# Vector-engine edge setup: how each group's window base is derived before the count build

A Trainium2 kernel in raw Bass, reviewed for correctness before it was run.

## The reference

~~~python
import numpy as np
import jax
import jax.numpy as jnp
def _softmax(x, axis=-1):
    return jax.nn.softmax(x, axis=axis)
def _gelu(x):
    return jax.nn.gelu(x, approximate=True)
def _silu(x):
    return jax.nn.silu(x)
def _sigmoid(x):
    return jax.nn.sigmoid(x)
def _layernorm(x, axis=-1, eps=1e-05):
    m = jnp.mean(x, axis=axis, keepdims=True)
    v = jnp.var(x, axis=axis, keepdims=True)
    return (x - m) / jnp.sqrt(v + eps)
def _scatter_add(tgt, idx, src, axis=0):
    return tgt.at[idx].add(src)
def _segment_sum(src, seg, n):
    return jax.ops.segment_sum(src, seg, n)
kernel_name = 'mk_gnn_resnorm_d2_gnn_r32_e4babc'
def setup_inputs(seed: int=0):
    np.random.seed(seed)
    _w = jnp.asarray
    def _rec_inputs():
        import jax
        import jax.numpy as jnp
        _gk = jax.random.key(seed)
        x = -0.0003713 + 1 * jax.random.normal(jax.random.fold_in(_gk, 1), (3125, 128), jnp.float32)
        _s = jax.random.randint(jax.random.fold_in(_gk, 2), (25000,), 0, 3125, jnp.int32)
        _d = jax.random.randint(jax.random.fold_in(_gk, 3), (25000,), 0, 3125, jnp.int32)
        _loop = jnp.arange(3125, dtype=jnp.int32)
        src = jnp.concatenate([_s, _d, _loop])
        dst = jnp.concatenate([_d, _s, _loop])
        _o = jnp.argsort(dst, stable=True)
        src = src[_o]
        dst = dst[_o]
        edge_type_64 = jax.random.randint(jax.random.fold_in(_gk, 12), (53125,), 0, 64, jnp.int32)
        return (x, src, dst, edge_type_64)
    x, src, dst, edge_type_64 = _rec_inputs()
    def _L0_gnn_setup():
        import jax, jax.numpy as jnp
        import numpy as np
        N_NODES = 3125
        N_EDGES = 18750
        HIDDEN = 128
        NUM_REL = 64
        key = jax.random.key(seed)
        ks = jax.random.split(key, 8)
        node_states = jax.random.normal(ks[0], (N_NODES, HIDDEN), dtype=jnp.float32)
        edge_index = jax.random.randint(ks[1], (2, N_EDGES), 0, N_NODES, dtype=jnp.int64)
        edge_type_ids = jax.random.randint(ks[2], (N_EDGES,), 0, NUM_REL, dtype=jnp.int64)
        s = 1.0 / np.sqrt(HIDDEN)
        W_self = jax.random.uniform(ks[3], (HIDDEN, HIDDEN), jnp.float32, -s, s)
        b_self = jax.random.uniform(ks[4], (HIDDEN,), jnp.float32, -s, s)
        W_msg = jax.random.uniform(ks[5], (HIDDEN, HIDDEN), jnp.float32, -s, s)
        b_msg = jax.random.uniform(ks[6], (HIDDEN,), jnp.float32, -s, s)
        rel_emb = jax.random.normal(ks[7], (NUM_REL, HIDDEN), dtype=jnp.float32)
        return {'node_states': node_states, 'edge_index': edge_index, 'edge_type_ids': edge_type_ids, 'W_self': W_self, 'b_self': b_self, 'W_msg': W_msg, 'b_msg': b_msg, 'rel_emb': rel_emb}
    _L0_gnn_all = _L0_gnn_setup()
    _L0_gnn_in = {k: v for k, v in _L0_gnn_all.items() if k in ('W_self', 'b_self', 'W_msg', 'b_msg', 'rel_emb')}
    del _L0_gnn_all
    def _L1_gnn_setup():
        import jax, jax.numpy as jnp
        import numpy as np
        N_NODES = 3125
        N_EDGES = 25000
        D = 128
        def segment_mean(vals, seg_ids, num_segments):
            summed = jax.ops.segment_sum(vals, seg_ids, num_segments=num_segments)
            deg = jax.ops.segment_sum(jnp.ones((vals.shape[0],), vals.dtype), seg_ids, num_segments=num_segments)
            return summed / jnp.maximum(deg, 1.0)[:, None]
        def sage_conv(x, src, dst, W_l, W_r, b, num_nodes):
            agg = segment_mean(x[src], dst, num_nodes)
            return agg @ W_l.T + b + x @ W_r.T
        def swish(h):
            return h * jax.nn.sigmoid(h)
        key = jax.random.key(seed)
        ks = jax.random.split(key, 8)
        s = 1.0 / np.sqrt(D)
        return {'x': jax.random.normal(ks[0], (N_NODES, D), jnp.float32), 'edge_index': jax.random.randint(ks[1], (2, N_EDGES), 0, N_NODES, jnp.int64), 'W1_l': jax.random.uniform(ks[2], (D, D), jnp.float32, -s, s), 'W1_r': jax.random.uniform(ks[3], (D, D), jnp.float32, -s, s), 'b1': jnp.zeros((D,), jnp.float32), 'W2_l': jax.random.uniform(ks[4], (D, D), jnp.float32, -s, s), 'W2_r': jax.random.uniform(ks[5], (D, D), jnp.float32, -s, s), 'b2': jnp.zeros((D,), jnp.float32)}
    _L1_gnn_all = _L1_gnn_setup()
    _L1_gnn_in = {k: v for k, v in _L1_gnn_all.items() if k in ('W1_l', 'W1_r', 'b1', 'W2_l', 'W2_r', 'b2')}
    del _L1_gnn_all
    return {'x': x, 'src': src, 'dst': dst, 'edge_type_64': edge_type_64, 'L0_gnn_W_self': _L0_gnn_in['W_self'], 'L0_gnn_b_self': _L0_gnn_in['b_self'], 'L0_gnn_W_msg': _L0_gnn_in['W_msg'], 'L0_gnn_b_msg': _L0_gnn_in['b_msg'], 'L0_gnn_rel_emb': _L0_gnn_in['rel_emb'], 'L1_gnn_W1_l': _L1_gnn_in['W1_l'], 'L1_gnn_W1_r': _L1_gnn_in['W1_r'], 'L1_gnn_b1': _L1_gnn_in['b1'], 'L1_gnn_W2_l': _L1_gnn_in['W2_l'], 'L1_gnn_W2_r': _L1_gnn_in['W2_r'], 'L1_gnn_b2': _L1_gnn_in['b2']}
def reference(x, src, dst, edge_type_64, L0_gnn_W_self, L0_gnn_b_self, L0_gnn_W_msg, L0_gnn_b_msg, L0_gnn_rel_emb, L1_gnn_W1_l, L1_gnn_W1_r, L1_gnn_b1, L1_gnn_W2_l, L1_gnn_W2_r, L1_gnn_b2):
    import jax
    import jax.numpy as jnp
    def _L0_gnn_ref(node_states, edge_index, edge_type_ids, W_self, b_self, W_msg, b_msg, rel_emb):
        import jax, jax.numpy as jnp
        import numpy as np
        N_NODES = 3125
        N_EDGES = 18750
        HIDDEN = 128
        NUM_REL = 64
        src = edge_index[0]
        dst = edge_index[1]
        n_nodes = node_states.shape[0]
        rel_ids = jnp.clip(edge_type_ids, 0, rel_emb.shape[0] - 1)
        rel_vec = rel_emb[rel_ids]
        msg = (node_states[src] + rel_vec) @ W_msg.T + b_msg
        agg = jax.ops.segment_sum(msg, dst, num_segments=n_nodes)
        deg = jax.ops.segment_sum(jnp.ones((dst.shape[0],), node_states.dtype), dst, num_segments=n_nodes)
        agg = agg / jnp.maximum(deg, 1.0)[:, None]
        return node_states @ W_self.T + b_self + agg
    def _L1_gnn_ref(x, edge_index, W1_l, W1_r, b1, W2_l, W2_r, b2):
        import jax, jax.numpy as jnp
        import numpy as np
        N_NODES = 3125
        N_EDGES = 25000
        D = 128
        def segment_mean(vals, seg_ids, num_segments):
            summed = jax.ops.segment_sum(vals, seg_ids, num_segments=num_segments)
            deg = jax.ops.segment_sum(jnp.ones((vals.shape[0],), vals.dtype), seg_ids, num_segments=num_segments)
            return summed / jnp.maximum(deg, 1.0)[:, None]
        def sage_conv(x, src, dst, W_l, W_r, b, num_nodes):
            agg = segment_mean(x[src], dst, num_nodes)
            return agg @ W_l.T + b + x @ W_r.T
        def swish(h):
            return h * jax.nn.sigmoid(h)
        src, dst = (edge_index[0], edge_index[1])
        n = x.shape[0]
        h = sage_conv(x, src, dst, W1_l, W1_r, b1, n)
        h = swish(h)
        out = sage_conv(h, src, dst, W2_l, W2_r, b2, n)
        return out
    edge_index = jnp.stack([src, dst])
    x = _layernorm(x + _L0_gnn_ref(x, edge_index, edge_type_64, L0_gnn_W_self, L0_gnn_b_self, L0_gnn_W_msg, L0_gnn_b_msg, L0_gnn_rel_emb), axis=-1)
    x = _layernorm(x + _L1_gnn_ref(x, edge_index, L1_gnn_W1_l, L1_gnn_W1_r, L1_gnn_b1, L1_gnn_W2_l, L1_gnn_W2_r, L1_gnn_b2), axis=-1)
    return x
_drawn_inputs = setup_inputs
def setup_inputs(seed=0):
    import zlib
    import numpy as np
    out = dict(_drawn_inputs(seed))
    spreads = {'L1_gnn_b1': (0.0, 0.1), 'L1_gnn_b2': (0.0, 0.1)}
    factors = {}
    for name, (base, spread) in spreads.items():
        noise = np.random.default_rng([zlib.crc32(name.encode()), seed]).standard_normal(out[name].shape)
        drawn = base * np.exp(spread * noise) if base else spread * noise
        out[name] = jnp.asarray(drawn.astype(out[name].dtype))
    for name, factor in factors.items():
        out[name] = (out[name] * factor).astype(out[name].dtype)
    return out
~~~

## The kernel before

This version passed the check below.

Parts that the change does not touch are left out, as marked.

~~~python
from contextlib import ExitStack
import numpy as np
import concourse.bass as bass
from concourse import mybir
ALU = mybir.AluOpType
ACT = mybir.ActivationFunctionType
AX = mybir.AxisListType
F32 = mybir.dt.float32
F16 = mybir.dt.float16
I32 = mybir.dt.int32
U32 = mybir.dt.uint32
DVE = mybir.EngineType.DVE
P = 128
N = 3125
D = 128
E = 53125
RELATIONS = 64
TILES = 416
FULL_TILES = E // P
GROUP = 2
GROUPS = TILES // GROUP
DEPTH = 2
WINDOW = 24
BLOCKS = (N + P - 1) // P
ROWS = BLOCKS + 1
HALF = ROWS // 2
COMBINED = BLOCKS * WINDOW
WIDTH = 3152
CHUNK = 512
CHUNKS = (N + CHUNK - 1) // CHUNK
LAST = N - CHUNK * (CHUNKS - 1)
SUB = CHUNK // P
SPLIT = 2048.0
EARLY = 5
PERIOD = 34
LEAD = 40
PER_STEP = 2
STEPS = (ROWS - 2) // PER_STEP
EARLY_DONE = STEPS * DEPTH
MOST_EDGES = 2048.0
MOST_VALUE = 60000.0
PEAKS = 3 + 2 * CHUNKS
EPS = 1e-5
NO_NODE = 4096
WEIGHTS = ("w_msg", "w_self", "w1_l", "w1_r", "w2_l", "w2_r")
assert LEAD + PERIOD * (EARLY - 1) + EARLY_DONE < GROUPS - DEPTH and ROWS % 2 == 0
assert WIDTH >= N - 1 + WINDOW and HALF * WINDOW <= 512 and LAST <= P and CHUNKS == 7
def gnn_program(nc, x, src_t, dst_t, type_t, first_dst, rel_emb, w_msg, w_self, w1_l, w1_r,
                w2_l, w2_r, b_self, b_msg, b1, b2, x1_dram, h_dram, rdeg_dram, sum_dram, out):
    with ExitStack() as ctx:
        def sb(name, shape, dtype=F32):
            return ctx.enter_context(nc.sbuf_tensor(name, shape, dtype))
        def sem(name):
            return ctx.enter_context(nc.semaphore(name))
        A = sb("counts", [P, ROWS, WIDTH], F16)
# ... lines 56 to 61 left out
        WORK = 7480
# ... lines 63 to 71 left out
        PADDED = TILES + 2 * GROUP
# ... lines 73 to 77 left out
        fetched = flat.rearrange("p (g t) -> p g t", g=DEPTH)
        base_i, at = view(at, GROUPS, I32)
        hot, at = view(at, DEPTH * GROUP * COMBINED, F16)
        M = hot.rearrange("p (g t c) -> p g t c", g=DEPTH, t=GROUP)
        hot, at = view(at, DEPTH * GROUP * P, F16)
        LOW = hot.rearrange("p (g t c) -> p g t c", g=DEPTH, t=GROUP)
        hot, at = view(at, DEPTH * GROUP * P, F16)
        TYPE = hot.rearrange("p (g t c) -> p g t c", g=DEPTH, t=GROUP)
        hot, at = view(at, 2 * GROUP * P, F16)
        DIST = hot.rearrange("p (g t c) -> p g t c", g=2, t=GROUP)
        hot, at = view(at, DEPTH * GROUP * WINDOW, F16)
        WIN = hot.rearrange("p (g t c) -> p g t c", g=DEPTH, t=GROUP)
        early_sum, at = view(at, CHUNK)
        build_end = at
        STAGED = 20
# ... lines 93 to 99 left out
        type_i, at = staged(at, TILES)
        first_i, at = staged(at, GROUPS)
        block_i, at = staged(at, TILES)
        low_i, at = staged(at, TILES)
        off_middle = stage[:, at:at + TILES]
        floors = stage[:, at + TILES:at + TILES + GROUPS]
        at = 0
        second, at = view(at, BLOCKS * 2 * D, F16)
# ... lines 108 to 131 left out
        ps = ctx.enter_context(nc.psum_tensor("ps", [P, 8, 512], F32))
        DEG, DENSE, TURN = 4, 5, 7
        EARLY_HI, EARLY_LO = 4, 5
# ... lines 135 to 138 left out
        pads_zero = sem("pads_zero")
        edge_step = sem("edge_step")
        scalars_ready = sem("scalars_ready")
        x_hi = sem("x_hi")
# ... lines 143 to 188 left out
        IN_SLOT = [(CHUNKS + 1) // 2, CHUNKS // 2]
# ... lines 190 to 277 left out
        G_TURN, G_DENSE = slice(0, P), slice(P, P + D)
# ... lines 279 to 435 left out
        def general_vector(dve):
            def general():
                dve.wait_ge(gs_edges, 48)
                nc.vector.tensor_copy(g_dst_f, g_dst)
                nc.vector.tensor_scalar(g_type, g_type, 0, RELATIONS - 1, ALU.max, ALU.min
                                        ).then_inc(gs_lists, 1)
                dve.wait_ge(gs_lists, 1)
                dve.wait_ge(gs_setup, 4)
                sums = ps[:].rearrange("p b c -> p (b c)")[:, 0:N]
                for k in range(4):
# ... lines 446 to 457 left out
                    if k == 0:
                        nc.vector.tensor_scalar(g_rdeg, sums, 1.0, None, ALU.max)
                        nc.vector.tensor_scalar(g_bias_rows[32:33], sums[32:33], 1.0, None,
                                                ALU.min).then_inc(gs_lists, 1)
# ... lines 462 to 513 left out
        def _(sp):
            sp.dma_start(dst_i, dst_t).then_inc(edges_in, 16)
            sp.dma_start(first_i, first_dst.partition_broadcast(P)).then_inc(edges_in, 16)
            sp.dma_start(src_i, src_t).then_inc(edges_in, 16)
            sp.dma_start(type_i, type_t).then_inc(edges_in, 16)
# ... lines 519 to 664 left out
                                                bias=edge_f[:, column(tile + t), 3])
                last.then_inc(a_dist, 1)
                act.wait_ge(a_dist, group + 1)
                nc.scalar.activation(TYPE[:, slot], DIST[:, slot], ACT.Relu, scale=-1.0,
                                     bias=1.0).then_inc(a_hot, 1)
            def group_pair(first, _):
                for j in range(DEPTH):
                    act.wait_ge(added, first + (j + 1))
                    act.wait_ge(a_hot, first + (j + 1))
                    one_hots(first + j, j)
            def early_end(k):
                act.wait_ge(early_done, k + 1)
                act.wait_ge(early_free, k + 1)
                nc.scalar.activation(early_sum, ps[:, EARLY_LO], ACT.Copy, scale=1.0 / SPLIT
                                     ).then_inc(early_scaled, 1)
            act.sem_inc(a_hot, 2)
            build(group_pair, early_end=early_end, eng=act)
            act.wait_ge(added, GROUPS + 2)
            for layer in range(3):
                to_table = (table1, table0, None)[layer]
                def lead(half, slot, nodes, layer=layer):
                    q = position(layer, half, slot)
                    if layer or 2 * half + slot >= EARLY:
                        act.wait_ge(agg_done, aggregated(layer, half, slot) + 1)
                        act.wait_ge(dense_done, q - 1)
                        act.wait_ge(lo_ready, q - 1 if layer < 2 else 2 * CHUNKS)
                        nc.scalar.activation(mean_T[:, slot, 0:nodes],
                                             ps[:, 2 * slot + 1, 0:nodes], ACT.Copy,
                                             scale=1.0 / SPLIT).then_inc(lo_scaled, 1)
                    act.wait_ge(turned, q + 1)
                    free(act, dense_done, q)
                    nc.scalar.copy(own_T[:, 0:nodes], ps[:, TURN, 0:nodes]
                                   ).then_inc(own_T_ready, 1)
                def post(half, slot, nodes, layer=layer, to_table=to_table):
                    q = position(layer, half, slot)
                    part = LAST if nodes == LAST else P
                    count = 1 if nodes == LAST else SUB
                    scratch = mean_T[:, slot].rearrange("p (t d) -> p t d", t=SUB)
                    if layer == 1:
                        act.wait_ge(dense_done, q + 1)
                        nc.scalar.activation(rows(scratch, nodes),
                                             dense_rows(DENSE + slot, nodes), ACT.Sigmoid
                                             ).then_inc(sigmoid_done, 1)
                    else:
                        act.wait_ge(ln_step, ln_steps(layer, half, slot) + 2)
                        free(act, rows_ready, q)
                        nc.scalar.activation(std[0:part, 0:count], moments[0:part, 0:count, 1],
                                             ACT.Sqrt, bias=eps_col[0:part]
                                             ).then_inc(std_ready, 1)
                    if layer < 2:
                        act.wait_ge(rows_ready, q + 1)
                        nc.scalar.activation(table_rows(to_table, half, slot, nodes, 0),
                                             rows(own[:, slot], nodes), ACT.Copy
                                             ).then_inc(hi_ready, 1)
                        act.wait_ge(rest_ready, q + 1)
                        nc.scalar.activation(table_rows(to_table, half, slot, nodes, 1),
                                             rows(scratch, nodes), ACT.Copy, scale=SPLIT
                                             ).then_inc(lo_ready, 1)
                lead_and_post(act, layer, lead, post)
            general_scalar(act)
        @block.tensor
        def _(pe):
            def count(group, slot):
                pe.wait_ge(v_hot, group + 1)
                pe.wait_ge(p_hot, group + 2)
                pe.wait_ge(a_hot, group + 3)
                pe.wait_ge(added, group + 1)
                cut = HALF * WINDOW
                low, high = 2 * slot, 2 * slot + 1
                for t in range(GROUP):
                    first = t == 0
                    nc.tensor.matmul(ps[:, low, 0:cut], LOW[:, slot, t], M[:, slot, t, 0:cut],
                                     start=first, stop=not first, skip_group_check=True)
                    nc.tensor.matmul(ps[:, high, 0:COMBINED - cut], LOW[:, slot, t],
                                     M[:, slot, t, cut:COMBINED],
                                     start=first, stop=not first, skip_group_check=True)
                    last = nc.tensor.matmul(ps[:, high, COMBINED - cut:cut],
                                            TYPE[:, slot, t], WIN[:, slot, t],
                                            start=False, stop=not first, skip_group_check=True)
                last.then_inc(counted, 1)
            def multiply(b, chunk_at):
                edge = isinstance(b, int)
                for part, bank in ((0, EARLY_HI), (1, EARLY_LO)):
                    block_at = b if edge else bass.ds(b, 1)
                    stationary = table0[:, block_at, part, :]
                    moving = A[:, block_at, chunk_at]
                    if not edge:
                        stationary, moving = stationary.squeeze(1), moving.squeeze(1)
                    last = nc.tensor.matmul(ps[:, bank, :], stationary, moving,
                                            start=edge and b == 0, stop=edge and b > 0,
                                            skip_group_check=True)
                return last
            def early_start(k):
                pe.wait_ge(early_summed, k + 1)
                multiply(0, columns_of(k))
            def early_end(k):
                multiply(ROWS - 1, columns_of(k)).then_inc(early_done, 1)
            def columns_of(k):
                return bass.ds(k * CHUNK, CHUNK) if not isinstance(k, int) else slice(
                    k * CHUNK, (k + 1) * CHUNK)
            def group_pair(first, early_block):
                for j in range(DEPTH):
                    count(first + j, j)
                    if early_block:
                        early_block(j)
            pe.wait_ge(x_lo, 1)
            build(group_pair, early_start, lambda k, b: multiply(b, columns_of(k)), early_end,
                  eng=pe)
            pe.wait_ge(added, GROUPS + 2)
            pe.wait_ge(early_summed, EARLY + 1)
            pe.wait_ge(constants, 8)
            pe.wait_ge(weights_in, 16 * 10)
            def aggregate(layer, half, slot, nodes):
                table = (table0, table1, table0)[layer]
                blocks = ROWS if layer == 0 else BLOCKS
                at = nodes_at(half, slot, nodes)
                for part in range(2):
                    for b in range(blocks):
                        last = nc.tensor.matmul(ps[:, 2 * slot + part, 0:nodes],
                                                table[:, b, part, :], A[:, b, at],
                                                start=b == 0, stop=b == blocks - 1)
                last.then_inc(agg_done, 1)
            for chunk in range(EARLY, CHUNKS):
                aggregate(0, chunk // 2, chunk % 2, CHUNK if chunk < CHUNKS - 1 else LAST)
            pe.wait_ge(work_zeroed, 1)
            for layer in range(3):
                if layer:
                    pe.wait_ge(lo_ready, layer * CHUNKS)
                def lead(half, slot, nodes, layer=layer):
                    q = position(layer, half, slot)
                    if layer:
                        pe.wait_ge(summed, aggregated(layer, half, slot) - 1)
                        aggregate(layer, half, slot, nodes)
                    else:
                        free(pe, rdeg_ready, q)
                        nc.tensor.matmul(ps[:, DEG, 0:nodes], ones_h[:],
                                         A[:, BLOCKS, nodes_at(half, slot, nodes)],
                                         start=True, stop=True).then_inc(deg_done, 1)
                def turn(half, slot, nodes, layer=layer):
                    pe.wait_ge(own_loaded[slot], before(layer, half, slot) * 16 + 16)
                    free(pe, own_T_ready, position(layer, half, slot))
                    for t in range(1 if nodes == LAST else SUB):
                        size = min(P, nodes)
                        last = nc.tensor.transpose(ps[:, TURN, t * P:t * P + size],
                                                   own[0:size, slot, t, :],
                                                   ident[0:size, 0:size])
                    last.then_inc(turned, 1)
                def post(half, slot, nodes, layer=layer):
                    q = position(layer, half, slot)
                    pe.wait_ge(mean_ready, q + 1)
                    pe.wait_ge(own_T_ready, q + 1)
                    pe.wait_ge(y_ready, q + 1)
                    keep = 33 if layer == 0 else 1
                    for t in range(1 if nodes == LAST else SUB):
                        size = min(P, nodes)
                        at = slice(t * P, t * P + size)
                        to = ps[0:size, DENSE + slot, t * D:(t + 1) * D]
                        nc.tensor.matmul(to, mean_T[:, slot, at], weights[:, 2 * layer, :],
                                         start=True, stop=False)
                        nc.tensor.matmul(to, own_T[:, at], weights[:, 2 * layer + 1, :],
                                         start=False, stop=False)
                        last = nc.tensor.matmul(to, bias_rows[0:keep, at],
                                                bias[0:keep, layer, :],
                                                start=False, stop=True)
                    last.then_inc(dense_done, 1)
                if layer == 2:
                    pe.wait_ge(any_ready, 1)
                    nc.tensor.matmul(ps[0:1, DEG, 0:1], any_over, ones_col,
                                     start=True, stop=True).then_inc(over_counted, 1)
                lead_and_post(pe, layer, lead, post, turn)
            general_tensor(pe)
        @block.vector
        def _(dve):
            nc.vector.memset(stage_x[:, BLOCKS - 1:ROWS, :], 0.0).then_inc(pads_zero, 1)
            nc.vector.memset(edge_f[:, TILES:PADDED, :], -1.0)
            nc.vector.memset(peaks, 0.0)
            nc.vector.memset(limits[:, 0:1], (WINDOW - 1) / 2)
            nc.vector.memset(limits[:, 1:2], 0.0)
            nc.vector.memset(limits[:, 2:3], MOST_VALUE)
            nc.vector.memset(limits[:, 3:3 + CHUNKS], MOST_EDGES - 1)
            nc.vector.memset(limits[:, 3 + CHUNKS:PEAKS], MOST_VALUE)
            nc.vector.memset(off_middle[:, FULL_TILES:TILES], 0.0)
            nc.vector.memset(floors[:, 0:LEAD - 1], -1.0)
            for k in range(EARLY):
                end = LEAD - 1 + (k + 1) * PERIOD if k < EARLY - 1 else GROUPS
                nc.vector.memset(floors[:, LEAD - 1 + k * PERIOD:end], float(CHUNK * (k + 1)))
            nc.vector.memset(spare, 0.0).then_inc(edge_step, 1)
            for b in range(13, STAGED):
                nc.vector.memset(A[:, b, :].bitcast(U32), 0).then_inc(zeroed, 1)
            dve.wait_ge(edges_in, 64)
            nc.vector.tensor_scalar(low_i, src_i, P - 1, None, ALU.bitwise_and
                                    ).then_inc(edge_step, 1)
            nc.vector.tensor_scalar(block_i, src_i, P.bit_length() - 1, None,
                                    ALU.arith_shift_right).then_inc(edge_step, 1)
            nc.vector.tensor_tensor(offset_f.rearrange("p (g t) -> p g t", t=GROUP),
                                    dst_i.rearrange("p (g t) -> p g t", t=GROUP),
                                    first_i.unsqueeze(2).to_broadcast([P, GROUPS, GROUP]),
                                    ALU.subtract).then_inc(edge_step, 1)
            nc.vector.tensor_scalar(type_f, type_i, 0, RELATIONS - 1, ALU.max, ALU.min
                                    ).then_inc(edge_step, 1)
            nc.vector.tensor_copy(base_i, first_i).then_inc(edge_step, 1)
            dve.wait_ge(edge_step, 6)
            nc.vector.tensor_copy(low_f[:, 0:TILES], low_i).then_inc(edge_step, 1)
            nc.vector.scalar_tensor_tensor(combined_f, block_i, float(WINDOW), offset_f,
                                           ALU.mult, ALU.add).then_inc(edge_step, 1)
            middle = -(WINDOW - 1) / 2
            nc.vector.tensor_scalar(off_middle[:, 0:FULL_TILES], offset_f[:, 0:FULL_TILES],
                                    middle, None, ALU.add).then_inc(edge_step, 1)
            rest = E - FULL_TILES * P
            nc.vector.tensor_scalar(off_middle[0:rest, FULL_TILES:TILES],
                                    offset_f[0:rest, FULL_TILES:TILES],
                                    middle, None, ALU.add).then_inc(edge_step, 1)
            nc.vector.tensor_tensor(floors, floors, first_i, ALU.subtract
                                    ).then_inc(edge_step, 1)
            dve.wait_ge(edge_step, 11)
            nc.vector.tensor_reduce(peaks[:, 0:1], off_middle, AX.X, ALU.max,
                                    apply_absolute_value=True)
            nc.vector.tensor_reduce(peaks[:, 1:2], floors, AX.X, ALU.max
                                    ).then_inc(edge_step, 1)
            dve.wait_ge(edge_step, 12)
            dve.wait_ge(constants, 8)
            nc.vector.engine_nop().then_inc(scalars_ready, 1)
            dve.wait_ge(x_in, 48)
            nc.vector.tensor_reduce(peaks[:, 2:3], stage_x, AX.XY, ALU.max,
                                    apply_absolute_value=True).then_inc(edge_step, 1)
            dve.wait_ge(edge_step, 13)
            dve.wait_ge(x_hi, 1)
            nc.vector.tensor_tensor(stage_x, stage_x, table0[:, :, 0, :], ALU.subtract
                                    ).then_inc(x_rest, 1)
            dve.wait_ge(x_lo, 1)
            for b in (20, 21):
                nc.vector.memset(A[:, b, :].bitcast(U32), 0).then_inc(zeroed, 1)
            def one_hots(group, slot):
                tile = group * GROUP
                nc.vector.tensor_tensor(
                    WIN[:, slot],
                    iota_p[:, 0:WINDOW].unsqueeze(1).to_broadcast([P, GROUP, WINDOW]),
                    edge_f[:, columns(tile), 2:3].to_broadcast([P, GROUP, WINDOW]),
                    ALU.is_equal)
                for t in range(GROUP):
                    last = nc.vector.tensor_scalar(M[:, slot, t], iota_c,
                                                   edge_f[:, column(tile + t), 0],
                                                   None, ALU.is_equal)
                last.then_inc(v_hot, 1)
            def add(group, slot, base):
                dve.wait_ge(counted, group + 1)
                dve.wait_ge(added, group + 2)
                window = A[:, :, bass.ds(base, WINDOW)].rearrange("p (a b) w -> p a b w", a=2)
                counts = ps[:, 2 * slot:2 * slot + 2, 0:HALF * WINDOW].rearrange(
                    "p a (b w) -> p a b w", w=WINDOW)
                nc.vector.tensor_tensor(window, counts, window, ALU.add).then_inc(added, 1)
            def group_pair(first, _):
                base = nc.values_load_multi_w_load_instructions(
                    base_i[0:1, bass.ds(first, DEPTH)], engines=[DVE], min_val=0, max_val=N - 1,
                    skip_runtime_bounds_check_because="node numbers are below N")[1]
                for j in range(DEPTH):
                    one_hots(first + (j + 1), (j + 1) % DEPTH)
                    add(first + j, j, base[j])
            def early_end(k):
                dve.wait_ge(early_scaled, k + 1)
                nc.vector.tensor_tensor(early_sum, ps[:, EARLY_HI], early_sum, ALU.add
                                        ).then_inc(early_summed, 1)
            one_hots(0, 0)
            dve.wait_ge(zeroed, ROWS)
            nc.vector.engine_nop().then_inc(added, 2)
            nc.vector.engine_nop().then_inc(early_summed, 1)
            nc.vector.engine_nop().then_inc(early_free, 1)
            nc.vector.engine_nop().then_inc(y_ready, 2)
            build(group_pair, early_end=early_end, eng=dve)
            dve.wait_ge(added, GROUPS + 2)
            dve.wait_ge(early_stored, 16 * EARLY)
            nc.vector.memset(table1[:, BLOCKS - 1], 0.0)
            nc.vector.memset(bias_rows_all, 0.0).then_inc(bias_zero, 1)
            dve.wait_ge(bias_zero, 1)
            nc.vector.memset(bias_rows[0:1, :], 1.0).then_inc(work_zeroed, 1)
            dve.wait_ge(work_zeroed, 1)
            def peak(which, half, slot):
                return column(3 + which * CHUNKS + half * 2 + slot)
            for layer in range(3):
                def lead(half, slot, nodes, layer=layer):
                    q = position(layer, half, slot)
                    if layer == 0:
                        dve.wait_ge(deg_done, q + 1)
                        free(dve, rdeg_stored, q * 16)
                        free(dve, mean_ready, q)
                        nc.vector.tensor_reduce(peaks[:, peak(0, half, slot)],
                                                ps[:, DEG, 0:nodes], AX.X, ALU.max)
                        nc.vector.tensor_scalar(rdeg[:, 0:nodes], ps[:, DEG, 0:nodes], 1.0, None,
                                                ALU.max).then_inc(rdeg_step, 1)
                        free(dve, dense_done, q)
                        nc.vector.tensor_scalar(bias_rows[32:33, 0:nodes],
                                                ps[32:33, DEG, 0:nodes], 1.0, None, ALU.min
                                                ).then_inc(rdeg_step, 1)
                        dve.wait_ge(rdeg_step, q * 2 + 2)
                        nc.vector.reciprocal(rdeg[:, 0:nodes], rdeg[:, 0:nodes]
                                             ).then_inc(rdeg_ready, 1)
                    if layer or 2 * half + slot >= EARLY:
                        a = aggregated(layer, half, slot)
                        dve.wait_ge(lo_scaled, a + 1)
                        nc.vector.tensor_tensor(mean_T[:, slot, 0:nodes],
                                                ps[:, 2 * slot, 0:nodes],
                                                mean_T[:, slot, 0:nodes], ALU.add
                                                ).then_inc(summed, 1)
                        dve.wait_ge(summed, a + 1)
                    else:
                        dve.wait_ge(sum_loaded[slot], 16 * half + 16)
                    if layer == 0:
                        dve.wait_ge(rdeg_ready, q + 1)
                    else:
                        dve.wait_ge(rdeg_loaded, (q - (CHUNKS - 1)) * 16)
                    nc.vector.tensor_tensor(mean_T[:, slot, 0:nodes], mean_T[:, slot, 0:nodes],
                                            rdeg[:, 0:nodes], ALU.mult
                                            ).then_inc(mean_ready, 1)
                def post(half, slot, nodes, layer=layer):
                    q = position(layer, half, slot)
                    size = min(P, nodes)
                    count = 1 if nodes == LAST else SUB
                    mine = own[:, slot]
                    scratch = mean_T[:, slot].rearrange("p (t d) -> p t d", t=SUB)
                    dve.wait_ge(dense_done, q + 1)
                    if layer == 1:
                        dve.wait_ge(sigmoid_done, half * 2 + (slot + 1))
                        nc.vector.tensor_tensor(rows(mine, nodes),
                                                dense_rows(DENSE + slot, nodes),
                                                rows(scratch, nodes), ALU.mult
                                                ).then_inc(rows_ready, 1)
                    else:
                        before_it = mine if layer == 0 else residual
                        if layer == 2:
                            dve.wait_ge(residual_loaded, (half * 2 + (slot + 1)) * 16)
                        nc.vector.tensor_tensor(rows(mine, nodes),
                                                dense_rows(DENSE + slot, nodes),
                                                rows(before_it, nodes), ALU.add
                                                ).then_inc(y_ready, 1)
                        dve.wait_ge(y_ready, q + 3)
                        step = ln_steps(layer, half, slot)
                        for t in range(count):
                            last = nc.vector.bn_stats(stats[0:size, t], mine[0:size, t])
                        last.then_inc(ln_step, 1)
                        dve.wait_ge(ln_step, step + 1)
                        free(dve, rows_ready, q)
                        dve.sem_inc(waited, 1)
                        for t in range(count):
                            last = nc.vector.bn_aggr(moments[0:size, t], stats[0:size, t])
                        last.then_inc(ln_step, 1)
                        dve.wait_ge(std_ready, ln_chunks(layer, half, slot) + 1)
                        nc.vector.reciprocal(std[0:size, 0:count], std[0:size, 0:count]
                                             ).then_inc(ln_step, 1)
                        dve.wait_ge(ln_step, step + 3)
                        for t in range(count):
                            last = nc.vector.tensor_scalar(
                                mine[0:size, t], mine[0:size, t], moments[0:size, t, 0:1],
                                std[0:size, t:t + 1], ALU.subtract, ALU.mult)
                        last.then_inc(rows_ready, 1)
                    if layer < 2:
                        dve.wait_ge(rows_ready, q + 1)
                        if layer == 1:
                            values = mine[0:size, 0:count]
                            nc.vector.tensor_reduce(peaks[0:size, peak(1, half, slot)], values,
                                                    AX.XY, ALU.max, apply_absolute_value=True
                                                    ).then_inc(y_ready, 1)
                        dve.wait_ge(hi_ready, q + 1)
                        nc.vector.tensor_tensor(
                            rows(scratch, nodes), rows(mine, nodes),
                            table_rows((table1, table0)[layer], half, slot, nodes, 0),
                            ALU.subtract).then_inc(rest_ready, 1)
                if layer == 2:
                    dve.wait_ge(y_ready, 2 * CHUNKS + 2)
                    nc.vector.tensor_tensor(over, peaks, limits, ALU.is_gt).then_inc(over_step, 1)
                    dve.wait_ge(over_step, 1)
                    nc.vector.tensor_reduce(any_over, over, AX.X, ALU.max).then_inc(any_ready, 1)
                    dve.wait_ge(over_counted, 1)
                    nc.vector.tensor_copy(flag[0:1, :], ps[0:1, DEG, 0:1]).then_inc(flag_ready, 1)
                lead_and_post(dve, layer, lead, post)
            general_vector(dve)
def kernel(**inputs):
    import concourse.bacc as bacc
    from concourse.bass_utils import run_bass_kernel_spmd
    arrays = {}
    def lay(name, array):
        arrays[name] = np.ascontiguousarray(array)
    def edges(a, pad):
        a = np.asarray(a)
        padded = np.full(TILES * P, pad, a.dtype)
        padded[0:E] = a
        return padded.reshape(TILES, P).T
    dst = edges(inputs["dst"], NO_NODE)
    lay("x", inputs["x"])
    lay("src_t", edges(inputs["src"], 0))
    lay("dst_t", dst)
    lay("type_t", edges(inputs["edge_type_64"], 0))
    lay("first_dst", dst[0, ::GROUP])
    lay("rel_emb", inputs["L0_gnn_rel_emb"])
    for name, given in (("w_msg", "L0_gnn_W_msg"), ("w_self", "L0_gnn_W_self"),
                        ("w1_l", "L1_gnn_W1_l"), ("w1_r", "L1_gnn_W1_r"),
                        ("w2_l", "L1_gnn_W2_l"), ("w2_r", "L1_gnn_W2_r")):
        lay(name, np.asarray(inputs[given]).T)
    for name, given in (("b_self", "L0_gnn_b_self"), ("b_msg", "L0_gnn_b_msg"),
                        ("b1", "L1_gnn_b1"), ("b2", "L1_gnn_b2")):
        lay(name, np.asarray(inputs[given]).reshape(1, D))
    nc = bacc.Bacc("TRN2", target_bir_lowering=False, num_devices=1)
    args = {name: nc.dram_tensor(name, a.shape, mybir.dt.from_np(a.dtype),
                                 kind="ExternalInput").ap() for name, a in arrays.items()}
    for name, shape in (("x1_dram", (N, D)), ("h_dram", (N, D)), ("rdeg_dram", (P, N)),
                        ("sum_dram", (P, EARLY * CHUNK))):
        args[name] = nc.dram_tensor(name, shape, F32, kind="Internal").ap()
    args["out"] = nc.dram_tensor("out", (N, D), F32, kind="ExternalOutput").ap()
# ... lines 1072 to 1074 left out
~~~

## The change

The build adds each group's counts into a window of `A` that starts at `base_i`, while finished column chunks of `A` are already being multiplied for the first layer. The change makes `base_i` the larger of the group's first destination node and the floor its position allows. For node lists that respect the floors the base stays the first node. Lists that do not are still flagged by `peaks` and left to the general path.

~~~diff
--- before.py
+++ after.py
@@ -861,9 +861,9 @@
                                     first_i.unsqueeze(2).to_broadcast([P, GROUPS, GROUP]),
                                     ALU.subtract).then_inc(edge_step, 1)
             nc.vector.tensor_scalar(type_f, type_i, 0, RELATIONS - 1, ALU.max, ALU.min
                                     ).then_inc(edge_step, 1)
-            nc.vector.tensor_copy(base_i, first_i).then_inc(edge_step, 1)
+            nc.vector.tensor_tensor(base_i, floors, first_i, ALU.max).then_inc(edge_step, 1)
             dve.wait_ge(edge_step, 6)
             nc.vector.tensor_copy(low_f[:, 0:TILES], low_i).then_inc(edge_step, 1)
             nc.vector.scalar_tensor_tensor(combined_f, block_i, float(WINDOW), offset_f,
                                            ALU.mult, ALU.add).then_inc(edge_step, 1)
~~~

## The check

The check is the build for the chip, then a run in the instruction-level simulator with its race detector on. The run must end, and the outputs must be finite and agree with the reference within bounds. The ways it can end:

A. it passes
B. a data race: two accesses to the same memory (SBUF, PSUM or DRAM) that nothing orders, a PSUM bank conflict among them
C. a semaphore race: a wait that different increments can meet, or an increment or clear that is not ordered with a wait and can change what the wait sees
D. deadlock or hang: instructions wait on each other for ever, whether the build finds the cycle, the simulator stops, or the run times out
E. NaN or inf turns up in an output or on the way
F. wrong values: finite, but they differ from the reference by more than the check allows
G. a read of memory that was never written or still holds another tile's data, or an access out of bounds
H. the build refuses the kernel: no space, an operand or instruction that the hardware rules do not allow, or a check of the builder such as low-precision accumulation
I. the chip stops the program with an error

## The review, before the run

The only new instruction is `nc.vector.tensor_tensor(base_i, floors, first_i, ALU.max)`. It replaces a copy that read `first_i` alone, so the new dependency is on `floors`.

**Values.** `floors` is -1 in groups 0 to 38, then 512(k+1) from group 39 + 34k, with the last span ending at `GROUPS` = 208. All 208 columns are therefore written. A group holds 256 edges and a node has about 17, so a group advances about 15.06 nodes. Group 39 starts near node 587 against a floor of 512, and group 175 near 2635 against 2560. The maximum then equals `first_i`, so the bases do not change. `TILES` is 416 and `FULL_TILES` 415, so group 207 starts in a full tile and `NO_NODE` never becomes a base. `base + WINDOW` stays within `WIDTH` = 3152.

**Dtypes and shapes.** All three operands are [P, GROUPS]. An fp32 operand with an int32 one already occurs in `tensor_tensor(floors, floors, first_i, ALU.subtract)`. Node numbers are exact in fp32, and both SBUF inputs start at partition 0.

**Semaphore counts.** The replacement keeps its single `edge_step` increment. The spare memset gives 1, and low, block, offset, type and base give 2 to 6. The waits for 6, 11, 12 and 13 still match. Only the vector engine increments `edge_step` in the code shown.

**Order on `first_i`.** `dve.wait_ge(edges_in, 64)` covers all four 16-count loads, so the DMA data has landed.

**Order on `floors`, the least trusted place.** The writers are `nc.vector.memset(floors[:, 0:LEAD - 1], -1.0)` and the five memsets in the `EARLY` loop. None carries an increment. The next one is on `memset(spare, 0.0).then_inc(edge_step, 1)`, whose completion stands for the earlier memsets.

Before the change the first reader of `floors` was the subtraction, which comes after `dve.wait_ge(edge_step, 6)`. That wait includes the spare memset's increment. The new reader sits before that wait and is itself the sixth increment.

Between the memsets and the new read the queue has only `dve.wait_ge(edges_in, 64)`. That semaphore comes from SP loads issued at the start of the SP program with no wait on the vector engine, so it says nothing about the memsets. The `zeroed` increments in between are not waited on until `dve.wait_ge(zeroed, ROWS)`.

Program order is therefore all that joins the write to the read. The Trainium skill's VectorE page says the drain between vector instructions is not a data-visibility fence and that a same-engine read-after-write is treated as needing a semaphore. It also records that one intervening op removed the staleness in its measurement. Many ops intervene here, so the values would probably be right, but an ordering check does not count distance.

The surrounding code obeys the strict rule throughout. `bias_zero` is waited on between two vector memsets. `add` waits for `added` from its own previous add in the hot loop. `free(dve, rows_ready, q)` guards a same-engine overwrite of `moments`. Those waits would be wasted if the detector accepted program order on this engine.

**Later uses.** The in-place subtraction overwrites `floors` after the wait for 6, which includes the new read, so that write-after-read is ordered. `base_i` is loaded in `group_pair`, well after the waits for 11 and 13. PSUM, the early multiplication and the layer loops are untouched.

**Deadlock and numerics.** No wait was added or moved, and no count changed. No new path to NaN exists, because `floors` is fully written.

Chances: A 9%, B 86%, C 1%, D 0.5%, E 0.5%, F 1%, G 1%, H 1%, I 0%.

Forecast: B

## The result

The version failed with a data race.

~~~text
RaceCondition: Single-core race (core 0)
READ(counts) without proper synchronization with prior op WRITE(counts) which is DVE instruction #10, but this READ is only synchronized with DVE instructions through #0.
Prior Instruction I-3570 : DVE Memset out=[dt.float32@counts_set+37552:[[40976, 128], [1, 39]]] mode=Const constant=3212836864 
Current Instruction I-3589 : DVE TensorTensor out=[dt.int32@work_set+2048:[[7480, 128], [1, 208]]] in=[dt.float32@counts_set+37552:[[40976, 128], [1, 208]], dt.int32@counts_set+36096:[[40976, 128], [1, 208]]] op=AluOpType.max  update:S[edge_step]++1
~~~

## The repair

A later version passed the same check. Against the failing version:

~~~diff
--- before.py
+++ after.py
@@ -846,18 +846,19 @@
             nc.vector.memset(off_middle[:, FULL_TILES:TILES], 0.0)
             nc.vector.memset(floors[:, 0:LEAD - 1], -1.0)
             for k in range(EARLY):
                 end = LEAD - 1 + (k + 1) * PERIOD if k < EARLY - 1 else GROUPS
                 nc.vector.memset(floors[:, LEAD - 1 + k * PERIOD:end], float(CHUNK * (k + 1)))
             nc.vector.memset(spare, 0.0).then_inc(edge_step, 1)
             for b in range(13, STAGED):
                 nc.vector.memset(A[:, b, :].bitcast(U32), 0).then_inc(zeroed, 1)
             dve.wait_ge(edges_in, 64)
+            dve.wait_ge(edge_step, 1)
             nc.vector.tensor_scalar(low_i, src_i, P - 1, None, ALU.bitwise_and
                                     ).then_inc(edge_step, 1)
             nc.vector.tensor_scalar(block_i, src_i, P.bit_length() - 1, None,
                                     ALU.arith_shift_right).then_inc(edge_step, 1)
             nc.vector.tensor_tensor(offset_f.rearrange("p (g t) -> p g t", t=GROUP),
                                     dst_i.rearrange("p (g t) -> p g t", t=GROUP),
                                     first_i.unsqueeze(2).to_broadcast([P, GROUPS, GROUP]),
                                     ALU.subtract).then_inc(edge_step, 1)
             nc.vector.tensor_scalar(type_f, type_i, 0, RELATIONS - 1, ALU.max, ALU.min
~~~

## Why

The failing line is `nc.vector.tensor_tensor(base_i, floors, first_i, ALU.max)`. It reads `floors` before the vector engine has waited on anything that follows the writes to `floors`.

**Matching the message to the code.** The vector block opens with ten memsets up to and including the first one on `floors`:
- one each on `stage_x`, `edge_f` and `peaks` (1 to 3);
- five on `limits` (4 to 8);
- one on `off_middle` (9);
- `nc.vector.memset(floors[:, 0:LEAD - 1], -1.0)` (10).

That is the message's "DVE instruction #10". The other fields agree. `LEAD - 1` is 39, the width in `[1, 39]`. The constant 3212836864 is 0xBF800000, the bits of -1.0.

The reader I-3589 has `op=AluOpType.max`, 208 columns and an `edge_step` increment. It reads offsets 37552 and 36096, which are 1456 elements apart. The carving of `stage` gives the same distance from `first_i` to `floors`: 208 + 416 + 416 + 416.

**Why nothing orders the two.** None of the six `floors` memsets carries an increment. The first later instruction that raises `edge_step` is `nc.vector.memset(spare, 0.0).then_inc(edge_step, 1)`.

The only vector wait between these memsets and the new read is `dve.wait_ge(edges_in, 64)`. The four SP loads fill that semaphore, and as shown they start without waiting for the vector engine. It therefore tells the vector engine nothing about its own earlier writes. This is the message's "only synchronized with DVE instructions through #0".

The first wait that would help is `dve.wait_ge(edge_step, 6)`, on the line after the new instruction. The new instruction supplies the sixth increment itself. In the earlier version the first reader of `floors` was the subtraction after that wait. The replaced copy read only `first_i`, which `edges_in` covers.

**The repair.** The whole diff is one line, `dve.wait_ge(edge_step, 1)`, placed after the `edges_in` wait. At that point in the queue the only `edge_step` increment issued in the code shown is the one on the `spare` memset, so 1 can mean only that.

That memset follows all six `floors` memsets on the same engine. Since the run passed, the checker accepts its completion as covering them. The tool named only the first memset. The other five had the same gap, and the same wait closes it.

This is a cure, because the read now waits for a completion that comes after the writes. It does not merely quiet the checker. The four instructions between do not read `floors`, so the wait could instead stand directly before the `ALU.max` line (not run).

No increment count changes, so the waits for 6, 11, 12 and 13 mean what they did. The new base computation stays in the passing version, so its values were acceptable on the checked inputs.

**Not settled.** No run shows whether the unordered read ever returned a stale value. The failing run stopped on the ordering alone.

## On a chip

Probably no harm: the Trainium skill's VectorE page says the drain does not make a same-engine read-after-write safe, but also that one intervening vector operation removed the staleness it measured. Here twelve vector instructions stand between the last `floors` memset and the read (the `spare` memset, seven memsets of `A` and four edge operations). No chip run is shown; a stale read could give a group a wrong window start.

## The review in hindsight

The review named the cause and the right letter. The deciding step was to ask what orders `floors`, not only what fills it: "The new reader sits before that wait and is itself the sixth increment." It then removed the remaining candidates by showing that `edges_in` comes from SP loads and that `zeroed` is not waited on until later.

It also kept the likely value apart from the ordering check, and read the checker's strictness from `bias_zero` and `added`. That stopped the many intervening operations from counting as an order.

One small gap lies outside the decision. "The maximum then equals `first_i`" rests on an average of about 15.06 nodes per group, tested at two of the five floor steps, with no allowance for the spread of degrees. The `peaks` test on `floors` covers lists that break the floor, and the repaired version passed.

## What to carry to other kernels

When an instruction gains a new operand, find that operand's writers and the first wait that covers them all, then check that the instruction sits after that wait. This applies within one engine's queue too: the race detector here did not accept program order on the vector engine. A wait on a semaphore fed only by DMA loads that did not themselves wait for the engine orders the loaded data, not the engine's own earlier writes.
